# A change to a kernel

A Trainium2 kernel in raw Bass. Each change is traced through the code before it is run; then its result is given, and at the end why.

## The kernel

This version passes the check below. Parts that the changes do not touch are left out, as marked.

~~~python
from contextlib import ExitStack
import concourse.bass as bass
from concourse import mybir
F32 = mybir.dt.float32
BF16 = mybir.dt.bfloat16
U32 = mybir.dt.uint32
I32 = mybir.dt.int32
ALU = mybir.AluOpType
ACT = mybir.ActivationFunctionType
AX = mybir.AxisListType.X
P = 128
B, SEQ, D = 8, 256, 256
TILES = B * SEQ // P
SPARE = 4
KC = D // P
CTX = 77
H, HD, PAD = 16, 16, 32
# ... lines 18 to 22 left out
E_ROUTED, E_ALL, EH = 8, 10, 128
# ... lines 24 to 65 left out
SCALARS = ["alpha", "theta", "s_in", "s_k", "cn_b4", "gc_b3", "ar"]
MASKS = [("self", 512), ("keyA", 512), ("keyC", 512), ("swa0", 2 * (MEM + P)), ("swa1", 512),
         ("swam", 2 * MEM)]
def Bag(**things):
    return type("Bag", (), things)
def places(fields):
    at, out = 0, {}
# ... lines 73 to 78 left out
class SignalPool:
    def __init__(self, nc, ctx):
        self.nc, self.ctx, self.sems, self.raised, self.own = nc, ctx, {}, {}, {}
# ... lines 82 to 86 left out
    def lanes(self, name, n):
        sems = self.sems.setdefault(name, [])
        while len(sems) < n:
            sems.append(self.ctx.enter_context(self.nc.semaphore(f"{name}_{len(sems)}")))
        self.raised.setdefault(name, [0, 0])
        return sems
class Signals:
    def __init__(self, pool, stage, trips, lanes, ahead=(), **per):
        self.stage, self.trips, self.lanes, self.per = stage, trips, lanes, per
        at = {n: pool.called(stage, n) for n in per}
        self.sems = {n: pool.lanes(at[n], lanes) for n in per}
        self.before = [(sem, value) for n in ("done", "zT") if n in pool.sems
                       for sem, value in zip(pool.sems[n], pool.raised[n]) if value]
        self.base = {n: list(pool.raised[at[n]]) for n in per}
        for n, k in per.items():
            for lane in range(lanes):
                pool.raised[at[n]][lane] += trips * k + (n in ahead)
        self.ends = [pool.raised["done"][lane] for lane in (0, 1)]
    def up(self, name, lane=0):
        return self.sems[name][lane], 1
    def at(self, name, lane, trip, n):
        k = self.per[name]
        assert n <= k, (self.stage, name, n, k)
        return self.sems[name][lane], trip * k + (self.base[name][lane] + n)
class Chain:
    def __init__(self, eng, sig, lane, trip, name="dve_step"):
        self.eng, self.sig, self.lane, self.trip, self.name, self.n = eng, sig, lane, trip, name, 0
    def link(self, ins):
        self.n += 1
        ins.then_inc(*self.sig.up(self.name, self.lane))
        self.eng.wait_ge(*self.sig.at(self.name, self.lane, self.trip, self.n))
    def close(self):
        assert self.n == self.sig.per[self.name], (self.sig.stage, self.n)
# ... lines 120 to 122 left out
class Carve:
    def __init__(self, tensor, size):
        self.tensor, self.size, self.at = tensor, size, 0
    def take(self, *shape, dt=None):
        n = 1
        for s in shape:
            n *= s
        words = n if dt is None else (n + 1) // 2
        ap = self.tensor[:, self.at:self.at + words]
        self.at += words
        assert self.at <= self.size, (self.at, self.size)
        if dt is not None:
            ap = ap.bitcast(dt)
        if len(shape) == 2:
            ap = ap.rearrange("p (a b) -> p a b", a=shape[0])
        if len(shape) == 3:
            ap = ap.rearrange("p (a b c) -> p a b c", a=shape[0], b=shape[1])
        return ap
def enter(k, eng, sig):
    for sem, value in sig.before:
        eng.wait_ge(sem, value)
    sem, value = k.loaded[sig.stage]
    if value:
        eng.wait_ge(sem, value)
def hold(k, eng, name):
    eng.sem_inc(k.held[name], 1)
def x_of(k, trip, lane, lanes=2):
    return k.xs[:, bass.ts(trip * lanes + (lane + SPARE // 2), 2), :]
def bank(k, lane, i):
    return k.ps[:, 4 * lane + i, :]
def banks(k, lane, i, n):
    return k.ps[:, 4 * lane + i:4 * lane + i + n, :]
def w_of(k, stage, name, rows=None):
    at, n = k.pack[stage][name]
    ap = k.slot[stage][:, at:at + n]
    return ap if rows is None else ap.rearrange("p (r n) -> p r n", r=rows)
def row_of(k, stage, name):
    at, n = k.rows[stage][name]
    return k.rowslot[stage][0:1, at:at + n]
def spread_of(k, stage, name):
    at, n = k.spread[stage][name]
    return k.slot[stage][:, at:at + n]
def col_of(k, name, c=0, parts=P):
    at, _ = k.colpos[name]
    return k.cols[0:parts, at + c:at + c + 1]
def scalar_of(k, name, parts=P):
    i = SCALARS.index(name)
    return k.scalars[0:parts, i:i + 1]
def mask_of(k, name):
    at, n = k.maskpos[name]
# ... lines 173 to 178 left out
    for _ in range(3):
# ... lines 180 to 185 left out
        ins = v.bn_stats(st[:, 6 * t:6 * t + 6], src[:, t, :])
# ... lines 187 to 189 left out
        ins = v.bn_aggr(st[:, 12 + 2 * t:14 + 2 * t], st[:, 6 * t:6 * t + 6])
# ... lines 191 to 194 left out
        ins = v.tensor_scalar(dst[:, t, :], src[:, t, :], st[:, 12 + 2 * t:13 + 2 * t], st[:, 18 + t:19 + t],
                              ALU.subtract, ALU.mult)
    return ins
def norms_plan(k, stage):
    earlier = STAGES[STAGES.index(stage) - 1]
    fresh = 0 if earlier in k.stats_ready else {"L0_attn": TILES, "L3_attn": 2}.get(stage, 4)
    return Bag(sig=Signals(k.signals, stage, 1, 1, dve_step=2 + (fresh > 0) + RSQRT_STEPS),
               fresh=fresh, ready=k.stats_ready.get(earlier))
def stats_vector(k, dve, sig, lane, trip, lanes=2):
# ... lines 204 to 210 left out
    ch = Chain(dve, s.sig, 0, 0)
# ... lines 212 to 214 left out
        ins = v.bn_stats(of(t), k.xs[:, SPARE + t, :])
# ... lines 216 to 221 left out
        ins = v.bn_aggr(k.norm[:, t, :], of(t))
# ... lines 223 to 228 left out
    norm, rstd = k.norm[:, tiles, :], k.rstd[:, tiles]
    for t in (0, 1):
        ins = k.nc.vector.tensor_scalar(dst[:, t, :], x[:, t, :], norm[:, t, 0:1], rstd[:, t:t + 1], ALU.subtract,
                                        ALU.mult)
    return ins
def ln_vector(k, dve, sig, lane, trip, buf):
    dve.wait_ge(*sig.at("done", lane, trip, 0))
    hold(k, dve, "vector")
    ln_apply(k, trip, lane, 2, buf.z).then_inc(*sig.up("z", lane))
def transpose_z_tensor(k, pe, sig, lane, trip, src, out):
    for c in range(KC):
        for t in (0, 1):
            ins = k.nc.tensor.transpose(out[:, (2 * c + t) * P:(2 * c + t + 1) * P], src[:, t, c * P:(c + 1) * P],
                                        k.ident[:, :])
    return ins
def products(k, out, pairs, row=None, start=True):
    n = len(pairs) + (row is not None)
    for i, (lhsT, rhs) in enumerate(pairs):
        ins = k.nc.tensor.matmul(out, lhsT, rhs, start=start and i == 0, stop=i == n - 1)
    if row is not None:
        ins = k.nc.tensor.matmul(out, k.ones[0:1, 0:out.shape[0]], row, start=False, stop=True)
    return ins
def proj_feature(k, out, w, src, cols, n):
    return products(k, out, [(w[:, c, cols:cols + n], src[:, c, :]) for c in range(KC)])
def proj_token(k, out, src, t, w, row=None, kc=KC):
    return products(k, out, [(src[:, c, t:t + P], w[:, c, :]) for c in range(kc)], row)
def zT_tensor(k, pe, sig, trip, bufs, at=1):
    for lane, buf in enumerate(bufs):
        pe.wait_ge(*sig.at("z", lane, trip, 1))
        transpose_z_tensor(k, pe, sig, lane, trip, buf.z, bank(k, lane, at)).then_inc(*sig.up("zT_ps", lane))
def zT_scalar(k, act, sig, trip, bufs, at=1):
    for lane, buf in enumerate(bufs):
# ... lines 261 to 263 left out
def lane_buffers(k, lanes=2):
    c = Carve(k.arena, k.arena_size)
    bufs = []
    for _ in range(lanes):
        bufs.append(Bag(z=c.take(2, D), zT=c.take(KC, SEQ), st=c.take(22)))
    return c, bufs
LO, HI = 0, 4
def narrow(p, causal, w="", wide=False):
    return Bag(p=p, causal=causal, rounds=3 if causal else 2, nk=P if causal else CTX, w=w, wide=wide,
               vw=PAD if wide else VW, scale=1.0 / 16.0 if wide else 0.25)
def step(a, n, at):
    return Bag(a=a, n=n, at=at % 2)
def narrow_signals(a):
    per = dict(kv_ps=1, kv=1, q_ps=1, q=1, s_ps=a.rounds, top=a.rounds, part=4, mT_ps=1, mT=1, t_ps=a.rounds,
               prob=a.rounds, o_ps=2, raw=2, back_ps=1, rec=1, o=1)
    if a.causal:
        per.update(z=1, zT_ps=1, zT=1, k_ps=1, k=1)
    return {a.p + name: n for name, n in per.items()}
def narrow_buffers(c, st, causal, zs=1):
    keys = 2 * (SEQ if causal else CTX)
    return Bag(stage=st, z=[c.take(2, D) for _ in range(zs)], zT=c.take(KC, SEQ), qT=[c.take(KC, SEQ) for _ in (0, 1)],
               kT=[c.take(KC, keys) for _ in (0, 1)], v=[c.take(1 + causal, H, VW) for _ in (0, 1)],
               m=c.take(2, 4, 4), rest=c.take(2, 4, 4), parts=c.take(2, 4, PAD, dt=BF16), mT=c.take(SEQ, dt=BF16),
               prob=c.take(4, 4 * SEQ), prob1=c.take(4, 512 * causal), raw=c.take(4, SEQ), rec=c.take(2, H),
               o=c.take(2, D))
def keys_of(s, u):
    return s.kT[u.at][:, :, 0:2 * (SEQ if u.a.causal else CTX)]
def after(eng, s, u, name, i=1):
# ... lines 292 to 295 left out
def x_at(k, n):
    return k.xs[:, SPARE + 2 * n:SPARE + 2 * n + 2, :]
# ... lines 298 to 336 left out
    src = k.ps[:, HI:HI + 4, :]
    if not u.a.causal:
        out, src = s.m[:, r], src[:, :, 0:4 * CTX].rearrange("p i (j f) -> p i j f", j=4)
    elif r == 0:
        out, src = s.m[:, 0], src.rearrange("p i (j f) -> p i j f", j=4)
    else:
        out, src = s.m[:, 1, :, 2 * r - 2:2 * r], src.rearrange("p i (j f) -> p i j f", j=2)
# ... lines 344 to 347 left out
    part = lambda i: s.parts[:, :, :, i:12:3]
    done = s.sig.up(u.a.p + "part")
# ... lines 350 to 357 left out
def turn_tops_tensor(k, pe, s, u, b, at=0):
# ... lines 359 to 361 left out
        ins = k.nc.tensor.transpose(out[:, t * P:(t + 1) * P], s.parts[:, t].rearrange("p i r -> p (i r)"),
                                    k.identb[:, :])
    ins.then_inc(*s.sig.up(u.a.p + "mT_ps"))
def turn_tops_scalar(k, act, s, u, b, at=0):
# ... lines 366 to 389 left out
        ins = turned_pair(k, s, u, r, every, slice(0, CTX), 0, True)
# ... lines 391 to 398 left out
        ins = turned_pair(k, s, u, r - 1, every, first, 0, False)
# ... lines 400 to 415 left out
        at = j % 2 * SEQ
# ... lines 417 to 478 left out
        ins = proj_feature(k, k.ps[:, b, c * SEQ:(c + 1) * SEQ], w_of(k, s.stage, "wk" + u.a.w, KC), s.zT, c * P, P)
# ... lines 480 to 487 left out
        ins = proj_token(k, k.ps[:, b, t * D:(t + 1) * D], s.zT, t * P, w_of(k, s.stage, "wv" + u.a.w, KC))
# ... lines 489 to 496 left out
        ins = proj_feature(k, k.ps[:, b, c * SEQ:(c + 1) * SEQ], w_of(k, s.stage, "wq" + u.a.w, KC), src, c * P, P)
# ... lines 498 to 501 left out
        ins = k.nc.scalar.activation(s.qT[u.at][:, c, :], k.ps[:, b, c * SEQ:(c + 1) * SEQ], ACT.Identity,
                                     bias=col_of(k, f"{s.stage}_bq{u.a.w}", c))
# ... lines 504 to 506 left out
    turn_tensor(k, s.z[u.n % len(s.z)], k.ps[:, b, :]).then_inc(*s.sig.up(u.a.p + "zT_ps"))
# ... lines 508 to 514 left out
        ins = k.nc.vector.tensor_scalar(s.z[u.n % len(s.z)][:, t % 2, :], k.xs[:, SPARE + t, :], k.norm[:, t, 0:1],
                                        k.rstd[:, t:t + 1], ALU.subtract, ALU.mult)
# ... lines 517 to 1467 left out
def fp8_plan(k):
# ... lines 1469 to 1473 left out
    w = Bag(q=c.take(KC, D, dt=BF16), u=c.take(KC * D), power=c.take(KC * D), near=c.take(KC * D),
                        scale=c.take(1), **{n: c.take(2) for n in ("r", "rh", "rl", "sh", "sl", "e", "part", "r1", "r2")})
    norms = norms_plan(k, "L1_ffn")
    prep = Signals(k.signals, "L1_ffn", 1, 1, dve_step=k.steps["fp8_prep"], done=1)
    sig = Signals(k.signals, "L1_ffn", B // 2, 2, z=1, zT_ps=1, zT=1, q=1, out_ps=1, done=1,
                  dve_step=k.steps["L1_ffn"])
# ... lines 1480 to 1497 left out
def L1_ffn_vector(k, dve, s):
# ... lines 1499 to 1509 left out
    with dve.Fori(0, sig.trips) as trip:
        chains = [Chain(dve, sig, lane, trip) for lane in (0, 1)]
# ... lines 1512 to 1529 left out
GROUPS = NH1 // 4
# ... lines 1531 to 1533 left out
LAG, PROBS = 3, 5
# ... lines 1535 to 1553 left out
def rows_of_part(k, s, eng, n, i, queues):
    rows = s.moved.sems["rows"][0]
    part, qrows, krows = s.parts[0:NH1, i], s.qrows[n % 2], s.krows[n % 2]
# ... lines 1557 to 1574 left out
def group_scores_tensor(k, pe, s, n, g):
    mm, r, base = k.nc.tensor.matmul, g // 4, 3 * (g % 2)
# ... lines 1577 to 1590 left out
def group_prob_scalar(k, act, s, n, g):
# ... lines 1592 to 1595 left out
    base = 3 * (g % 2)
    k.nc.scalar.activation(s.prob[at % PROBS], k.ps[:, base:base + 3, :].rearrange("p b f -> p (b f)"), ACT.Exp,
                           scale=NH1 ** -0.5).then_inc(*s.sig.up("prob"))
# ... lines 1599 to 1610 left out
def group_values_tensor(k, pe, s, n, g):
    mm, v1, prob, b = k.nc.tensor.matmul, s.v1, s.prob[(n * GROUPS + g) % PROBS], 6 + n % 2
# ... lines 1613 to 1759 left out
def step_split_vector(k, dve, s, n, i):
    v, done, part = k.nc.vector, s.sig.up("split"), s.sig.up("parts")
# ... lines 1762 to 1856 left out
def put_vector(k, dve, s, n, half):
# ... lines 1858 to 1862 left out
    part = slice(8 * half, 8 * half + 8)
# ... lines 1864 to 1877 left out
SC = SLOTS // P
SH_HALF = SLOTS // 2
def memory_plan(k):
# ... lines 1881 to 1912 left out
    s.memory = sig(B, m_ps=4, m_sg=4, mT=4, swaT_ps=1, swaT=1, om_ps=1, om=1, omT_ps=1, omT=1, g1_ps=1, g1=1, g2_ps=1,
                   g2=1, gated=1, merged=1, part=1, done=1, stats=1)
# ... lines 1915 to 2250 left out
def memory_hidden_scalar(k, act, s, n, i):
# ... lines 2252 to 2254 left out
    for c in (2 * i, 2 * i + 1):
        ins = k.nc.scalar.activation(s.mT[n % 2][:, c, :], k.ps[:, 4 + i, c % 2 * SEQ:(c % 2 + 1) * SEQ], ACT.Sigmoid,
                                     bias=s.b1[:, c:c + 1])
# ... lines 2258 to 2523 left out
def slots_plan(k):
    c, bufs = lane_buffers(k, 1)
# ... lines 2526 to 2534 left out
    g = Bag(st=c.take(2, 6), mv=c.take(2, 2), var=c.take(2), rstd=c.take(2), t=c.take(2), z=c.take(2, D), zn=c.take(2, D),
            zT=c.take(KC, SEQ), a=c.take(KC, SEQ), b=c.take(KC, SEQ), c=c.take(KC, SEQ), prod=c.take(KC, SEQ),
            sum=c.take(KC, SEQ), ones=c.take(SEQ))
    norms = norms_plan(k, "L2_ffn")
    prep = Signals(k.signals, "L2_ffn", 1, 1, se=1, seT_ps=1, seT=1, dve_step=k.steps["slots_prep"])
    sig = Signals(k.signals, "L2_ffn", B, 1, z=1, zT_ps=1, zT=1, lT_ps=1, ex=1, l=1, l_ps=1, cmax=1, comb=1,
                  disp=1, dispT_ps=1, dispT_a=1, dispT_v=1, slots_ps=1, slots=1, combT_ps=1, combT_a=1, combT_v=1,
                  hid_ps=16, hid=16, proc_ps=2, proc=2, out_ps=1, slotted=1, dve_step=k.steps["L2_ffn"],
# ... lines 2543 to 2709 left out
def gelu_scalar(k, act, s, e, half, first, last):
    for j in range(first, last):
# ... lines 2712 to 2714 left out
        k.nc.scalar.activation(s.buf.hT[:, j, :], k.ps[:, 4 + j % 2, :], ACT.Gelu).then_inc(*s.sig.up("hid"))
def scan_z_scalar(k, act, s, n):
    act.wait_ge(*s.sig.at("g_zT_ps", 0, n, 1))
    for c in range(KC):
        ins = k.nc.scalar.activation(s.g.zT[:, c, :], k.ps[:, 7, c * SEQ:(c + 1) * SEQ], ACT.Identity,
                                     bias=col_of(k, "L3_attn_be", c), scale=col_of(k, "L3_attn_g", c))
# ... lines 2721 to 2734 left out
def L2_ffn_scalar(k, act, s):
# ... lines 2736 to 2738 left out
    act.wait_ge(*s.prep.at("seT_ps", 0, 0, 1))
    for c in range(KC):
        ins = a(buf.seT[:, c, :], flat(k.ps[:, 2 * c:2 * c + 2, :]), ACT.Copy, scale=col_of(k, "L2_ffn_gs", c))
    ins.then_inc(*s.prep.up("seT"))
    for step in range(B + 2):
# ... lines 2744 to 2746 left out
        if f is not None:
            act.wait_ge(*sig.at("zT_ps", 0, f, 1))
# ... lines 2749 to 2756 left out
        if f is not None:
            act.wait_ge(*sig.at("l", 0, f, 1))
            for i in range(SC):
                ins = a(buf.ex[:, i, :], buf.l[:, i * SEQ:(i + 1) * SEQ], ACT.Exp,
                        bias=buf.m[:, i:i + 1], accum_out=buf.m[:, SC + i:SC + i + 1])
# ... lines 2762 to 2764 left out
        if f is not None:
            act.wait_ge(*sig.at("cmax", 0, f, 1))
            comb = buf.l.rearrange("p (t n) -> p t n", t=2)
            for t in (0, 1):
                ins = a(comb[:, t, :], flat(k.ps[:, 2 * t:2 * t + 2, :]), ACT.Exp,
                        bias=buf.m[:, 2 * SC + t:2 * SC + t + 1], accum_out=buf.m[:, 2 * SC + 2 + t:2 * SC + 3 + t])
# ... lines 2771 to 2773 left out
        if f is not None:
            act.wait_ge(*sig.at("dispT_ps", 0, f, 1))
            a(buf.disp[:, 0, :], flat(k.ps[:, 0:2, :]), ACT.Copy).then_inc(*sig.up("dispT_a"))
        if e is not None:
            gelu_scalar(k, act, s, e, 1, 4, 8)
        if f is not None:
            act.wait_ge(*sig.at("slots_ps", 0, f, 1))
            for c in range(KC):
                ins = a(buf.slotsT[:, c, :], flat(k.ps[:, 2 * c:2 * c + 2, :]), ACT.Copy,
                        scale=col_of(k, "L2_ffn_gx", c))
# ... lines 2784 to 2787 left out
            a(flat(buf.combT[:, 0:SC // 2, :]), flat(k.ps[:, 0:2, :]), ACT.Copy).then_inc(*sig.up("combT_a"))
# ... lines 2789 to 2844 left out
def L2_ffn_vector(k, dve, s):
    sig, buf, v = s.sig, s.buf, k.nc.vector
    flat = lambda ap: ap.rearrange("p b f -> p (b f)")
    prep = Chain(dve, s.prep, 0, 0)
# ... lines 2849 to 2852 left out
    rms_vector(k, prep, buf.slots, buf.slots, buf.out, buf.norm, SC).then_inc(*s.prep.up("se"))
    dve.wait_ge(*s.prep.at("seT", 0, 0, 1))
    prep.close()
    for step in range(B + 2):
        e, f, n = in_steps(step - 1), in_steps(step), in_steps(step - 2)
        if f is not None:
# ... lines 2859 to 2863 left out
            rms_vector(k, ch, buf.z, buf.zn, buf.sq, buf.norm, 2).then_inc(*sig.up("z"))
# ... lines 2865 to 2867 left out
        if f is not None:
# ... lines 2869 to 2877 left out
            v.tensor_reduce(buf.m[:, 2 * SC:2 * SC + 2], k.ps[:, 0:4, :].rearrange("p (t h) f -> p t (h f)", t=2), AX,
# ... lines 2879 to 2892 left out
        if e is not None:
            dve.wait_ge(*sig.at("out_ps", 0, e, 1))
            hold(k, dve, "vector")
            x = x_at(k, e)
# ... lines 2897 to 2900 left out
        if f is not None:
# ... lines 2902 to 2905 left out
            ch.link(v.reciprocal(buf.rec, buf.m[:, 2 * SC + 2:2 * SC + 4]))
            ch.close()
FW = 2 * HD
def features_plan(k):
    st = "L3_xattn"
    c = Carve(k.arena, k.arena_size)
    s = Bag(stage=st, z=[c.take(2, D)], zT=c.take(KC, SEQ), qT=[c.take(4, SEQ) for _ in (0, 1)],
            kT=[c.take(4, CTX) for _ in (0, 1)], v=[c.take(1, H, FW) for _ in (0, 1)], vz=c.take(D), m=c.take(2, 4, 4),
            rest=c.take(2, 4, 4), parts=c.take(2, 4, PAD, dt=BF16), mT=c.take(SEQ, dt=BF16), prob=c.take(4, 4 * SEQ),
            raw=c.take(4, SEQ), sums=c.take(SEQ), rec=c.take(2, 4, 4), o=c.take(2, H * FW), oT=c.take(4, SEQ),
            pick_sum=c.take(4, PAD), bias=c.take(1), norms=norms_plan(k, st))
# ... lines 2917 to 2923 stand in the diff
def features_k_tensor(k, s, u, b):
    ctxT, wf = k.ctxT[:, :, u.n * CTX:(u.n + 1) * CTX], w_of(k, s.stage, "wf", 4)
    for c in range(4):
        ins = k.nc.tensor.matmul(k.ps[:, b, c * CTX:(c + 1) * CTX], wf[:, c, :], ctxT[:, c // 2, :], start=True,
                                 stop=True)
    ins.then_inc(*s.sig.up("k_ps"))
def features_v_tensor(k, s, u, b):
    ctxT, wv = k.ctxT[:, :, u.n * CTX:(u.n + 1) * CTX], w_of(k, s.stage, "wv", KC)
    products(k, k.ps[0:CTX, b, 0:D], [(ctxT[:, c, :], wv[:, c, :]) for c in range(KC)]).then_inc(*s.sig.up("v_ps"))
def features_q_tensor(k, s, u, b):
    wf = w_of(k, s.stage, "wf", 4)
    for c in range(4):
        half = slice(c % 2 * 64, (c % 2 + 1) * 64)
# ... lines 2937 to 2939 left out
def features_sums_tensor(k, s, u, b):
# ... lines 2941 to 2945 left out
    ins.then_inc(*s.sig.up("sum_ps"))
def features_q_scalar(k, act, s, u, b):
    after(act, s, u, "q_ps")
    k.nc.scalar.activation(s.qT[u.at].rearrange("p (c f) q -> p f c q", f=2),
                           k.ps[:, b:b + 2, :].rearrange("p f (c q) -> p f c q", c=2), ACT.Exp,
                           scale=col_of(k, "sign"), bias=s.bias).then_inc(*s.sig.up("q"))
def features_k_scalar(k, act, s, u, b):
    after(act, s, u, "k_ps")
    k.nc.scalar.activation(flat(s.kT[u.at]), k.ps[:, b, 0:4 * CTX], ACT.Exp, scale=col_of(k, "sign"), bias=s.bias)\
        .then_inc(*s.sig.up("k"))
def features_v_scalar(k, act, s, u):
    v, vz = s.v[u.at][0:CTX, 0], cut(s.vz[0:CTX], h=H)
    after(act, s, u, "vz")
    k.nc.scalar.activation(v[:, :, 0:HD], vz, ACT.Exp)
    k.nc.scalar.activation(v[:, :, HD:FW], vz, ACT.Exp, scale=-1.0).then_inc(*s.sig.up("kv"))
def features_v_vector(k, dve, s, u, b):
# ... lines 2962 to 2964 left out
    k.nc.vector.tensor_tensor(s.vz[0:CTX], k.ps[0:CTX, b, 0:D], spread_of(k, s.stage, "bv")[0:CTX], ALU.add)\
        .then_inc(*s.sig.up("vz"))
# ... lines 2967 to 2983 left out
def L3_xattn_tensor(k, pe, s):
    enter(k, pe, s.sig)
    pe.wait_ge(*s.ready.at("signed", 0, 0, 1))
# ... lines 2987 to 2993 left out
    for p in range(B + 1):
# ... lines 2995 to 3005 left out
        if last:
# ... lines 3007 to 3010 left out
            ins.then_inc(*s.sig.up("sumT_ps"))
# ... lines 3012 to 3018 left out
        if last:
            after(pe, s, last, "o")
            wide_turn_tensor(k, s, 0).then_inc(*s.sig.up("oT_ps"))
# ... lines 3022 to 3028 left out
        if last:
            after(pe, s, last, "oT")
            token_out_tensor(k, s, s.oT, w_of(k, s.stage, "fc", 4), 1, 4).then_inc(*s.sig.up("out_ps"))
        if now:
            pair_outputs_tensor(k, pe, s, now, last, 0)
def L3_xattn_scalar(k, act, s):
    enter(k, act, s.sig)
    act.wait_ge(*s.ready.at("signed", 0, 0, 1))
# ... lines 3037 to 3040 left out
    for p in range(B + 1):
        now, last, _, soon, _ = neighbours(s.steps, p)
        if last:
            pair_raw_scalar(k, act, s, last, 1)
            act.wait_ge(*s.sig.at("sum_ps", 0, last.n, 1))
            k.nc.scalar.activation(s.sums, k.ps[:, 2, 0:SEQ], ACT.Copy).then_inc(*s.sig.up("sum"))
# ... lines 3047 to 3053 left out
        if last:
            after(act, s, last, "oT_ps")
            k.nc.scalar.activation(flat(s.oT), k.ps[:, 0:2, :].rearrange("p b f -> p (b f)"), ACT.Copy)\
                .then_inc(*s.sig.up("oT"))
# ... lines 3058 to 3065 left out
def L3_xattn_vector(k, dve, s):
    v = k.nc.vector
    enter(k, dve, s.sig)
    v.memset(s.parts, 0.0)
    v.memset(s.pick_sum, 0.0)
    v.tensor_tensor(s.bias, col_of(k, "L3_xattn_bf"), col_of(k, "sign"), ALU.mult).then_inc(*s.ready.up("zeros"))
    dve.wait_ge(*s.ready.at("zeros", 0, 0, 1))
    for j in range(4):
        ins = v.memset(s.pick_sum[:, j, j:j + 1], 1.0)
    ins.then_inc(*s.ready.up("signed"))
    norms_vector(k, dve, s.norms)
# ... lines 3077 to 3084 left out
            split_tops_vector(k, dve, s, now)
        if last:
            features_mean_vector(k, dve, s, last, 2)
        if soon:
            features_v_vector(k, dve, s, soon, 2)
        if later:
            turned_z_vector(k, dve, s, later, soon)
        if last:
            batch_done_vector(k, dve, s, last.n, 1)
def L3_xattn_gpsimd(k, pool, s):
    enter(k, pool, s.sig)
# ... lines 3096 to 3261 stand in the diff
        sb = lambda name, shape, dt=F32: ctx.enter_context(nc.sbuf_tensor(name, shape, dt))
        k = Bag(nc=nc, pack={}, rows={}, spread={}, slot={}, rowslot={}, loaded={}, steps=STEPS, stats_ready={})
        sizes = {}
        for st in STAGES:
            k.pack[st], n = places(PACKS[st])
            _, m = places(ROWS[st])
            spread, d = places([(name, D) for name in SPREAD.get(st, [])])
            k.spread[st] = {name: (at + n + m, w) for name, (at, w) in spread.items()}
            sizes[st] = (n, m, d)
        in_slot = lambda st: sizes[st][0] + sizes[st][2] + (sizes[st][1] if st != STAGES[0] else 0)
        slot_size = [max(in_slot(st) for st in STAGES[i::2]) for i in (0, 1)]
# ... lines 3273 to 3276 left out
        for st in STAGES:
            k.rows[st] = {name: (at + row_start[st], w) for name, (at, w) in places(ROWS[st])[0].items()}
        slots = [sb(f"weights_{i}", [P, slot_size[i]]) for i in (0, 1)]
        for i, st in enumerate(STAGES):
            k.slot[st] = slots[i % 2]
            k.rowslot[st] = slots[i % 2 if i else 1]
        k.xs = sb("x", [P, SPARE + TILES + SPARE, D])
        k.norm, k.stats = sb("norm", [P, TILES + SPARE, 2]), sb("stats", [P, (SPARE + TILES) * 6])
        k.rstd = sb("rstd", [P, TILES + SPARE])[:, :]
        k.var, k.newton = (sb(n, [P, TILES])[:, :] for n in ("var", "newton"))
        k.ctxT = sb("ctxT", [P, KC, B * CTX])
        k.ident, k.identb = sb("ident", [P, P]), sb("identb", [P, P], BF16)
# ... lines 3289 to 3293 left out
        k.scalars = sb("scalars", [P, len(SCALARS)])
# ... lines 3295 to 3297 left out
        k.arena_size = ARENA
        k.arena = sb("arena", [P, ARENA])
# ... lines 3300 to 3324 left out
        ends = {st: [(sem, value) for sem, value in zip(s[st].sig.sems["done"], s[st].sig.ends) if value]
# ... lines 3326 to 3336 left out
        def _(sp):
            def load(st):
                i = STAGES.index(st)
                if i >= 2:
                    for sem, value in ends[STAGES[i - 2]]:
                        sp.wait_ge(sem, value)
                n, m, _ = sizes[st]
                sem, _ = k.loaded[st]
                if n:
                    sp.dma_start(k.slot[st][:, 0:n], a["w_" + st][:, :]).then_inc(sem, 16)
# ... lines 3347 to 3352 left out
            sp.dma_start(k.xs[:, SPARE:SPARE + TILES, :], a["x"].rearrange("t p d -> p t d")).then_inc(x_loaded, 16)
# ... lines 3354 to 3356 left out
            sp.dma_start(first.z_mem[0:MEM, :], a["mem"][:, :]).then_inc(k.mem_loaded, 16)
            sp.dma_start(first.b12[0:3, :], a["b12"].unsqueeze(0).broadcast_to([3, HID + D])).then_inc(k.mem_loaded, 16)
            sp.dma_start(first.b2_all, a["b12"][HID:HID + D].unsqueeze(0).broadcast_to([P, D]))\
                .then_inc(k.mem_loaded, 16)
            for tile, name in constants:
                dst = tile[:, :, :] if name == "ctxT" else tile[:, :]
                src = a[name].rearrange("(c p) t -> p c t", p=P) if name == "ctxT" else a[name][:, :]
                sp.dma_start(dst, src).then_inc(const_loaded, 16)
            sp.dma_start(k.scalars[:, :], a["scalars"].broadcast_to([P, len(SCALARS)])).then_inc(const_loaded, 16)
            sp.dma_start(k.fp8_bias, a["fp8_bias"].unsqueeze(0).broadcast_to([P, D])).then_inc(const_loaded, 16)
# ... lines 3367 to 3421 left out
def layouts(i):
# ... lines 3423 to 3497 left out
    put(st, cn1=chunks(g(st, "cn_w1")), cn2=chunks(g(st, "cn_w2")), cn3=low(g(st, "cn_w3")), cn4=low(g(st, "cn_w4")),
        gc1=chunks(g(st, "gc_w1")), gc2=low(g(st, "gc_w2")), gc3=low(g(st, "gc_w3")))
# ... lines 3500 to 3552 left out
~~~

## The check

Each version is built for the chip and then run in the instruction-level simulator with its race detector on. The run must end, and the outputs must be finite and agree with the reference within bounds. A version can fail by a data race, a semaphore race, a deadlock, NaN or inf, wrong values, a read of memory that it has not written, or a refusal by the build. The simulator fills memory that was never written with NaN and refuses most reads of bytes that still belong to an earlier tile.

## Change 1, to the kernel above

~~~diff
--- before.py
+++ after.py
@@ -2917,7 +2917,8 @@
     a = narrow("", False, "", True)
     s.steps = [step(a, n, n) for n in range(B)]
     s.sig = Signals(k.signals, st, B, 1, z=1, zT_ps=1, zT=1, oT_ps=1, oT=1, out_ps=1, biased=1, done=1, stats=1, k_ps=1,
-                    k=1, v_ps=1, vz=1, sum_ps=1, sum=1, sumT_ps=1, **narrow_signals(a))
+                    k=1, v_ps=1, vz=1, sum_ps=1, sum=1, sumT_ps=1,
+                    **{name: n for name, n in narrow_signals(a).items() if name != "kv_ps"})
     s.ready = Signals(k.signals, st, 1, 1, signed=1, zeros=1)
     k.stats_ready[st] = s.sig.at("stats", 0, B - 1, 1)
     return s
@@ -3096,166 +3097,246 @@
     for n in range(B):
         bias_gpsimd(k, pool, s, n, "z", "fcb")
 CYCLES = 3
-GN = 4
+DUO = 2 * SEQ
+DUOS = B // 2
+UNITS = CYCLES * DUOS
 def coupling_plan(k):
-    c, bufs = lane_buffers(k)
-    for buf in bufs:
-        buf.o = [buf.z, c.take(2, D)]
-        buf.gT, buf.g1, buf.g2, buf.g2b, buf.gf = c.take(KC), c.take(1), c.take(1), c.take(P), c.take(1)
-        buf.h1, buf.h2, buf.h3, buf.tf = c.take(KC, SEQ), c.take(SEQ), c.take(SEQ), c.take(2)
-        buf.c0, buf.cp, buf.cn = c.take(2), c.take(2), c.take(2)
-    w = Bag(half_b=c.take(2), ar=c.take(3), zeros=c.take(P))
-    norms = norms_plan(k, "L3_ffn")
-    prep = Signals(k.signals, "L3_ffn", 1, 1, done=1)
-    sig = Signals(k.signals, "L3_ffn", B // 2, 2, z=1, g_ps=GN, gT=GN, oT_ps=CYCLES, oT=CYCLES,
-                  hid_ps=3 * CYCLES, hid=3 * CYCLES, tf_ps=CYCLES, tf=CYCLES, turn=CYCLES, done=1, stored=16,
-                  dve_step=k.steps["L3_ffn"])
-    return Bag(norms=norms, bufs=bufs, w=w, prep=prep, sig=sig)
+    st = "L3_ffn"
+    c = Carve(k.arena, k.arena_size)
+    s = Bag(stage=st, norms=norms_plan(k, st), z=[c.take(4, D) for _ in range(DUOS)],
+            oT=[c.take(KC, DUO) for _ in range(DUOS)], h1=[c.take(KC, DUO) for _ in (0, 1)], h2=c.take(DUO),
+            h3=c.take(DUO), th=c.take(DUO), c=c.take(2, SEQ), turn=[c.take(KC, SEQ) for _ in (0, 1)],
+            sums=c.take(KC, B), g1=c.take(B), g2=c.take(B), gf=c.take(B), base=c.take(B), cn4=c.take(P), gc3=c.take(P),
+            half_b=c.take(2), range_=c.take(2), tenth=c.take(1))
+    s.sig = Signals(k.signals, st, B, 1, back_ps=1, done=1, stored=16)
+    s.ready = Signals(k.signals, st, 1, 1, consts=1, g_ps=3, g=3, base=1)
+    s.start = Signals(k.signals, st, DUOS, 1, z=1, zT_ps=1, zT=1, zT_v=1, sums=1)
+    s.unit = Signals(k.signals, st, UNITS, 1, h1_ps=2, h1=2, h2_ps=1, h2=1, h3_ps=1, h3=1, tf_ps=1, tf=1, coupling=2,
+                     product=2, turned=2)
+    return s
+def duo_xs(k, p):
+    return k.xs[:, SPARE + 4 * p:SPARE + 4 * p + 4, :]
+def turn_banks(p):
+    return (6, 7) if p % 2 == 0 else (4, 5)
+def duo_zT_tensor(k, pe, s, p):
+    pe.wait_ge(*s.start.at("z", 0, p, 1))
+    if p >= 2:
+        pe.wait_ge(*s.start.at("zT", 0, p - 2, 1))
+        pe.wait_ge(*s.start.at("zT_v", 0, p - 2, 1))
+    for c in range(KC):
+        for t in range(4):
+            ins = k.nc.tensor.transpose(k.ps[:, turn_banks(p)[c], t * P:(t + 1) * P],
+                                        s.z[p][:, t, c * P:(c + 1) * P], k.ident[:, :])
+    ins.then_inc(*s.start.up("zT_ps"))
+def first_hidden_tensor(k, pe, s, u, c):
+    p, w = u % DUOS, w_of(k, s.stage, "cn1", KC)
+    if c == 0 and u < DUOS:
+        pe.wait_ge(*s.start.at("zT", 0, p, 1))
+        pe.wait_ge(*s.start.at("zT_v", 0, p, 1))
+    elif c == 0:
+        pe.wait_ge(*s.unit.at("turned", 0, u - DUOS, 2))
+    if u:
+        pe.wait_ge(*s.unit.at("h1", 0, u - 1, c + 1))
+    products(k, k.ps[:, c, :], [(w[:, i, c * P:(c + 1) * P], s.oT[p][:, i, :]) for i in range(KC)])\
+        .then_inc(*s.unit.up("h1_ps"))
+def second_hidden_tensor(k, pe, s, u):
+    w = w_of(k, s.stage, "cn2", KC)
+    pe.wait_ge(*s.unit.at("h1", 0, u, 2))
+    if u:
+        pe.wait_ge(*s.unit.at("h2", 0, u - 1, 1))
+    products(k, k.ps[:, 2, :], [(w[:, i, :], s.h1[u % 2][:, i, :]) for i in range(KC)]).then_inc(*s.unit.up("h2_ps"))
+def third_hidden_tensor(k, pe, s, u):
+    pe.wait_ge(*s.unit.at("h2", 0, u, 1))
+    if u:
+        pe.wait_ge(*s.unit.at("h3", 0, u - 1, 1))
+    products(k, k.ps[0:64, 3, :], [(w_of(k, s.stage, "cn3"), s.h2)]).then_inc(*s.unit.up("h3_ps"))
+def local_coupling_tensor(k, pe, s, u):
+    pe.wait_ge(*s.unit.at("h3", 0, u, 1))
+    if u:
+        pe.wait_ge(*s.unit.at("tf", 0, u - 1, 1))
+    products(k, k.ps[:, 4, :], [(s.cn4[0:64], s.h3[0:64])]).then_inc(*s.unit.up("tf_ps"))
+def global_net_tensor(k, pe, s, i):
+    if i == 0:
+        w = w_of(k, s.stage, "gc1", KC)
+        pe.wait_ge(*s.start.at("sums", 0, DUOS - 1, 1))
+        ins = products(k, k.ps[:, 7, 0:B], [(w[:, c, :], s.sums[:, c, :]) for c in range(KC)])
+    elif i == 1:
+        pe.wait_ge(*s.ready.at("g", 0, 0, 1))
+        ins = products(k, k.ps[0:64, 7, B:2 * B], [(w_of(k, s.stage, "gc2"), s.g1)])
+    else:
+        pe.wait_ge(*s.ready.at("g", 0, 0, 2))
+        ins = products(k, k.ps[:, 7, 2 * B:3 * B], [(s.gc3[0:64], s.g2[0:64])])
+    ins.then_inc(*s.ready.up("g_ps"))
+def tokens_back_tensor(k, pe, s, n):
+    p, h = n // 2, n % 2
+    pe.wait_ge(*s.unit.at("turned", 0, UNITS - DUOS + p, h + 1))
+    if n >= 2:
+        pe.wait_ge(*s.sig.at("done", 0, n - 2, 1))
+    for t in (0, 1):
+        for c in range(KC):
+            ins = k.nc.tensor.transpose(k.ps[:, 6 + h, (KC * t + c) * P:(KC * t + c + 1) * P],
+                                        s.oT[p][:, c, (2 * h + t) * P:(2 * h + t + 1) * P], k.ident[:, :])
+    ins.then_inc(*s.sig.up("back_ps"))
 def L3_ffn_tensor(k, pe, s):
-    sig, mm, st = s.sig, k.nc.tensor.matmul, "L3_ffn"
-    enter(k, pe, sig)
-    gc1, gc2, gc3 = w_of(k, st, "gc1", KC), w_of(k, st, "gc2"), w_of(k, st, "gc3")
-    cn1, cn2, cn3, cn4 = w_of(k, st, "cn1", KC), w_of(k, st, "cn2", KC), w_of(k, st, "cn3"), w_of(k, st, "cn4")
-    with pe.Fori(0, sig.trips) as trip:
-        def net(i):
-            for lane, buf in enumerate(s.bufs):
-                g = bank(k, lane, 3)
-                pe.wait_ge(*(sig.at("gT", lane, trip, i) if i else sig.at("z", lane, trip, 1)))
-                if i == 0:
-                    for c in range(KC):
-                        ins = products(k, g[:, c:c + 1], [(buf.z[:, t, c * P:(c + 1) * P], col_of(k, "mean"))
-                                                          for t in (0, 1)])
-                elif i == 1:
-                    ins = products(k, g[:, 4:5], [(gc1[:, c, :], buf.gT[:, c:c + 1]) for c in range(KC)])
-                elif i == 2:
-                    ins = products(k, g[0:64, 8:9], [(gc2, buf.g1)])
-                else:
-                    ins = products(k, g[:, 12:13], [(buf.g2b[0:64, :], gc3[0:64, :])])
-                ins.then_inc(*sig.up("g_ps", lane))
-        net(0)
-        for i in range(CYCLES):
-            for lane, buf in enumerate(s.bufs):
-                if i:
-                    pe.wait_ge(*sig.at("turn", lane, trip, i))
-                transpose_z_tensor(k, pe, sig, lane, trip, buf.o[i % 2], bank(k, lane, 0))\
-                    .then_inc(*sig.up("oT_ps", lane))
-            if i == 0:
-                net(1)
-            for lane, buf in enumerate(s.bufs):
-                pe.wait_ge(*sig.at("oT", lane, trip, i + 1))
-                for c in range(KC):
-                    ins = proj_feature(k, bank(k, lane, 1)[:, c * SEQ:(c + 1) * SEQ], cn1, buf.zT, c * P, P)
-                ins.then_inc(*sig.up("hid_ps", lane))
-            if i == 0:
-                net(2)
-            for lane, buf in enumerate(s.bufs):
-                pe.wait_ge(*sig.at("hid", lane, trip, 3 * i + 1))
-                proj_feature(k, bank(k, lane, 2)[:, 0:SEQ], cn2, buf.h1, 0, P).then_inc(*sig.up("hid_ps", lane))
-            if i == 0:
-                net(3)
-            for lane, buf in enumerate(s.bufs):
-                pe.wait_ge(*sig.at("hid", lane, trip, 3 * i + 2))
-                products(k, bank(k, lane, 0)[0:64, 0:SEQ], [(cn3, buf.h2)]).then_inc(*sig.up("hid_ps", lane))
-            for lane, buf in enumerate(s.bufs):
-                pe.wait_ge(*sig.at("hid", lane, trip, 3 * i + 3))
-                if i == 0:
-                    pe.wait_ge(*sig.at("gT", lane, trip, GN))
-                for t in (0, 1):
-                    ins = products(k, bank(k, lane, 3)[:, t:t + 1], [(buf.h3[0:64, t * P:(t + 1) * P], cn4[0:64, :])])
-                ins.then_inc(*sig.up("tf_ps", lane))
+    enter(k, pe, s.sig)
+    duo_zT_tensor(k, pe, s, 0)
+    pe.wait_ge(*s.ready.at("consts", 0, 0, 1))
+    first_hidden_tensor(k, pe, s, 0, 0)
+    duo_zT_tensor(k, pe, s, 1)
+    first_hidden_tensor(k, pe, s, 0, 1)
+    duo_zT_tensor(k, pe, s, 2)
+    duo_zT_tensor(k, pe, s, 3)
+    for u in range(1, UNITS + 3):
+        if u < UNITS:
+            first_hidden_tensor(k, pe, s, u, 0)
+        if u == 2:
+            global_net_tensor(k, pe, s, 1)
+        if 0 <= u - 2 < UNITS:
+            if u == 2:
+                global_net_tensor(k, pe, s, 2)
+            local_coupling_tensor(k, pe, s, u - 2)
+        if u - 1 < UNITS:
+            second_hidden_tensor(k, pe, s, u - 1)
+        if UNITS - DUOS <= u - 3:
+            for h in (0, 1):
+                tokens_back_tensor(k, pe, s, 2 * (u - 3 - UNITS + DUOS) + h)
+        if u < UNITS:
+            first_hidden_tensor(k, pe, s, u, 1)
+        if u - 1 < UNITS:
+            third_hidden_tensor(k, pe, s, u - 1)
+        if u == 1:
+            global_net_tensor(k, pe, s, 0)
+def first_gelu_scalar(k, act, s, u, c):
+    act.wait_ge(*s.unit.at("h1_ps", 0, u, c + 1))
+    k.nc.scalar.activation(s.h1[u % 2][:, c, :], k.ps[:, c, :], ACT.Gelu, bias=col_of(k, "L3_ffn_cb1", c))\
+        .then_inc(*s.unit.up("h1"))
+def second_gelu_scalar(k, act, s, u):
+    act.wait_ge(*s.unit.at("h2_ps", 0, u, 1))
+    k.nc.scalar.activation(s.h2, k.ps[:, 2, :], ACT.Gelu, bias=col_of(k, "L3_ffn_cb2")).then_inc(*s.unit.up("h2"))
+def third_gelu_scalar(k, act, s, u):
+    act.wait_ge(*s.unit.at("h3_ps", 0, u, 1))
+    k.nc.scalar.activation(s.h3[0:64], k.ps[0:64, 3, :], ACT.Gelu, bias=col_of(k, "L3_ffn_cb3", 0, 64))\
+        .then_inc(*s.unit.up("h3"))
+def local_coupling_scalar(k, act, s, u):
+    act.wait_ge(*s.unit.at("tf_ps", 0, u, 1))
+    if u:
+        act.wait_ge(*s.unit.at("coupling", 0, u - 1, 2))
+    k.nc.scalar.activation(s.th, k.ps[:, 4, :], ACT.Tanh, bias=s.half_b[:, 0:1], scale=0.5).then_inc(*s.unit.up("tf"))
+def duo_zT_scalar(k, act, s, p):
+    act.wait_ge(*s.start.at("zT_ps", 0, p, 1))
+    k.nc.scalar.activation(s.oT[p][:, 0, :], k.ps[:, turn_banks(p)[0], :], ACT.Copy).then_inc(*s.start.up("zT"))
+def global_net_scalar(k, act, s, i):
+    act.wait_ge(*s.ready.at("g_ps", 0, 0, i + 1))
+    if i == 0:
+        ins = k.nc.scalar.activation(s.g1, k.ps[:, 7, 0:B], ACT.Gelu, bias=col_of(k, "L3_ffn_gb1"), scale=1.0 / SEQ)
+    elif i == 1:
+        ins = k.nc.scalar.activation(s.g2[0:64], k.ps[0:64, 7, B:2 * B], ACT.Gelu, bias=col_of(k, "L3_ffn_gb2", 0, 64))
+    else:
+        ins = k.nc.scalar.activation(s.gf, k.ps[:, 7, 2 * B:3 * B], ACT.Tanh, bias=s.half_b[:, 1:2], scale=0.5)
+    ins.then_inc(*s.ready.up("g"))
 def L3_ffn_scalar(k, act, s):
-    sig, a = s.sig, k.nc.scalar.activation
-    enter(k, act, sig)
-    with act.Fori(0, sig.trips) as trip:
-        def net(i):
-            for lane, buf in enumerate(s.bufs):
-                g = bank(k, lane, 3)
-                act.wait_ge(*sig.at("g_ps", lane, trip, i + 1))
-                if i == 0:
-                    ins = a(buf.gT, g[:, 0:KC], ACT.Copy)
-                elif i == 1:
-                    ins = a(buf.g1, g[:, 4:5], ACT.Gelu, bias=col_of(k, "L3_ffn_gb1"))
-                elif i == 2:
-                    ins = a(buf.g2b[0:64, :], g[0:64, 8:9].broadcast_to([64, P]), ACT.Gelu,
-                            bias=col_of(k, "L3_ffn_gb2", 0, 64))
-                else:
-                    ins = a(buf.gf, g[:, 12:13], ACT.Tanh, bias=s.w.half_b[:, 1:2], scale=0.5)
-                ins.then_inc(*sig.up("gT", lane))
-        net(0)
-        for i in range(CYCLES):
-            for lane, buf in enumerate(s.bufs):
-                act.wait_ge(*sig.at("oT_ps", lane, trip, i + 1))
-                a(buf.zT.rearrange("p c t -> p (c t)"), bank(k, lane, 0), ACT.Copy).then_inc(*sig.up("oT", lane))
-            if i == 0:
-                net(1)
-            for lane, buf in enumerate(s.bufs):
-                act.wait_ge(*sig.at("hid_ps", lane, trip, 3 * i + 1))
-                for c in range(KC):
-                    ins = a(buf.h1[:, c, :], bank(k, lane, 1)[:, c * SEQ:(c + 1) * SEQ], ACT.Gelu,
-                            bias=col_of(k, "L3_ffn_cb1", c))
-                ins.then_inc(*sig.up("hid", lane))
-            if i == 0:
-                net(2)
-            for lane, buf in enumerate(s.bufs):
-                act.wait_ge(*sig.at("hid_ps", lane, trip, 3 * i + 2))
-                a(buf.h2, bank(k, lane, 2)[:, 0:SEQ], ACT.Gelu, bias=col_of(k, "L3_ffn_cb2"))\
-                    .then_inc(*sig.up("hid", lane))
-            if i == 0:
-                net(3)
-            for lane, buf in enumerate(s.bufs):
-                act.wait_ge(*sig.at("hid_ps", lane, trip, 3 * i + 3))
-                a(buf.h3[0:64, :], bank(k, lane, 0)[0:64, 0:SEQ], ACT.Gelu, bias=col_of(k, "L3_ffn_cb3", 0, 64))\
-                    .then_inc(*sig.up("hid", lane))
-            for lane, buf in enumerate(s.bufs):
-                act.wait_ge(*sig.at("tf_ps", lane, trip, i + 1))
-                a(buf.tf, bank(k, lane, 3)[:, 0:2], ACT.Tanh, bias=s.w.half_b[:, 0:1], scale=0.5)\
-                    .then_inc(*sig.up("tf", lane))
+    enter(k, act, s.sig)
+    act.wait_ge(*s.ready.at("consts", 0, 0, 1))
+    duo_zT_scalar(k, act, s, 0)
+    first_gelu_scalar(k, act, s, 0, 0)
+    duo_zT_scalar(k, act, s, 1)
+    first_gelu_scalar(k, act, s, 0, 1)
+    duo_zT_scalar(k, act, s, 2)
+    duo_zT_scalar(k, act, s, 3)
+    for u in range(1, UNITS + 2):
+        if u < UNITS:
+            first_gelu_scalar(k, act, s, u, 0)
+        if u == 2:
+            global_net_scalar(k, act, s, 1)
+            global_net_scalar(k, act, s, 2)
+        if u >= 2:
+            local_coupling_scalar(k, act, s, u - 2)
+        if u - 1 < UNITS:
+            second_gelu_scalar(k, act, s, u - 1)
+        if u < UNITS:
+            first_gelu_scalar(k, act, s, u, 1)
+        if u - 1 < UNITS:
+            third_gelu_scalar(k, act, s, u - 1)
+        if u == 1:
+            global_net_scalar(k, act, s, 0)
+def duo_z_vector(k, s, p):
+    v = k.nc.vector
+    for t in range(4):
+        ins = v.tensor_scalar(s.z[p][:, t, :], duo_xs(k, p)[:, t, :], k.norm[:, 4 * p + t, 0:1],
+                              k.rstd[:, 4 * p + t:4 * p + t + 1], ALU.subtract, ALU.mult)
+    ins.then_inc(*s.start.up("z"))
+def duo_zT_vector(k, dve, s, p):
+    dve.wait_ge(*s.start.at("zT_ps", 0, p, 1))
+    k.nc.vector.tensor_copy(s.oT[p][:, 1, :], k.ps[:, turn_banks(p)[1], :]).then_inc(*s.start.up("zT_v"))
+def duo_sums_vector(k, dve, s, p):
+    dve.wait_ge(*s.start.at("zT", 0, p, 1))
+    dve.wait_ge(*s.start.at("zT_v", 0, p, 1))
+    k.nc.vector.tensor_reduce(s.sums[:, :, 2 * p:2 * p + 2], s.oT[p].rearrange("p c (n q) -> p c n q", n=2), AX, ALU.add)\
+        .then_inc(*s.start.up("sums"))
+def twist_vector(k, dve, s, u, h):
+    v, p = k.nc.vector, u % DUOS
+    at, coupling, turn = slice(h * SEQ, (h + 1) * SEQ), s.c[:, h, :], s.turn[h]
+    if h == 0:
+        dve.wait_ge(*s.unit.at("tf", 0, u, 1))
+    if u:
+        dve.wait_ge(*s.unit.at("turned", 0, u - 1, h + 1))
+    v.tensor_scalar(coupling, s.th[:, at], s.range_[:, 1:2], s.base[:, 2 * p + h:2 * p + h + 1], ALU.mult, ALU.add)\
+        .then_inc(*s.unit.up("coupling"))
+    dve.wait_ge(*s.unit.at("coupling", 0, u, h + 1))
+    if u >= DUOS:
+        dve.wait_ge(*s.unit.at("turned", 0, u - DUOS, h + 1))
+    v.tensor_tensor(turn, s.oT[p][:, :, at], coupling.unsqueeze(1).broadcast_to([P, KC, SEQ]), ALU.mult)\
+        .then_inc(*s.unit.up("product"))
+    dve.wait_ge(*s.unit.at("product", 0, u, h + 1))
+    v.tensor_tensor(s.oT[p][:, 0, at], s.oT[p][:, 0, at], turn[:, 1, :], ALU.add)
+    v.tensor_tensor(s.oT[p][:, 1, at], s.oT[p][:, 1, at], turn[:, 0, :], ALU.subtract).then_inc(*s.unit.up("turned"))
+def tokens_back_vector(k, dve, s, n):
+    x = x_at(k, n)
+    dve.wait_ge(*s.sig.at("back_ps", 0, n, 1))
+    k.nc.vector.tensor_tensor(x, x, k.ps[:, 6 + n % 2, :].rearrange("p (t d) -> p t d", t=2), ALU.add)\
+        .then_inc(*s.sig.up("done"))
 def L3_ffn_vector(k, dve, s):
-    v, sig, w = k.nc.vector, s.sig, s.w
-    enter(k, dve, s.prep)
+    v = k.nc.vector
+    enter(k, dve, s.sig)
     norms_vector(k, dve, s.norms)
-    b4, b3 = scalar_of(k, "cn_b4"), scalar_of(k, "gc_b3")
-    v.tensor_scalar(w.half_b[:, 0:1], b4, 0.5, None, ALU.mult)
-    v.tensor_scalar(w.half_b[:, 1:2], b3, 0.5, None, ALU.mult)
-    v.tensor_scalar(w.ar[:, 0:1], scalar_of(k, "ar"), 0.7, None, ALU.mult)
-    v.tensor_scalar(w.ar[:, 1:2], scalar_of(k, "ar"), 0.3, None, ALU.mult).then_inc(*s.prep.up("done"))
-    enter(k, dve, sig)
-    with dve.Fori(0, sig.trips) as trip:
-        chains = [Chain(dve, sig, lane, trip) for lane in (0, 1)]
-        for lane, buf in enumerate(s.bufs):
-            ln_vector(k, dve, sig, lane, trip, buf)
-        for lane, buf in enumerate(s.bufs):
-            ch = chains[lane]
-            dve.wait_ge(*sig.at("gT", lane, trip, GN))
-            ch.link(v.tensor_scalar(buf.c0[:, 0:1], buf.gf, w.ar[:, 0:1], 0.1, ALU.mult, ALU.add))
-        for i in range(CYCLES):
-            for lane, buf in enumerate(s.bufs):
-                ch = chains[lane]
-                o, n = buf.o[i % 2], buf.o[(i + 1) % 2]
-                dve.wait_ge(*sig.at("tf", lane, trip, i + 1))
-                ch.link(v.tensor_scalar(buf.cp, buf.tf, w.ar[:, 1:2], buf.c0[:, 0:1], ALU.mult, ALU.add))
-                ch.link(v.tensor_scalar(buf.cn, buf.cp, -1.0, None, ALU.mult))
-                q = D // 4
-                for t in (0, 1):
-                    for j, (src, c) in enumerate(((2, buf.cp), (3, buf.cn), (0, buf.cn), (1, buf.cp))):
-                        ins = v.scalar_tensor_tensor(n[:, t, j * q:(j + 1) * q], o[:, t, src * q:(src + 1) * q],
-                                                     c[:, t:t + 1], o[:, t, j * q:(j + 1) * q], ALU.mult, ALU.add)
-                ins.then_inc(*sig.up("turn", lane))
-        for lane, buf in enumerate(s.bufs):
-            x = x_of(k, trip, lane)
-            dve.wait_ge(*sig.at("turn", lane, trip, CYCLES))
-            v.tensor_tensor(x, x, buf.o[CYCLES % 2], ALU.add).then_inc(*sig.up("done", lane))
-            chains[lane].close()
+    duo_z_vector(k, s, 0)
+    v.tensor_scalar(s.half_b[:, 0:1], scalar_of(k, "cn_b4"), 0.5, None, ALU.mult)
+    v.tensor_scalar(s.half_b[:, 1:2], scalar_of(k, "gc_b3"), 0.5, None, ALU.mult)
+    for half, sign in ((slice(0, 64), 1.0), (slice(64, 128), -1.0)):
+        v.memset(s.tenth[half], 0.1 * sign)
+        for i, part in enumerate((0.7, 0.3)):
+            v.tensor_scalar(s.range_[half, i:i + 1], k.scalars[half, SCALARS.index("ar"):SCALARS.index("ar") + 1],
+                            part * sign, None, ALU.mult)
+    v.tensor_copy(s.cn4[0:64], w_of(k, s.stage, "cn4")[0:64].broadcast_to([64, P]))
+    v.tensor_copy(s.gc3[0:64], w_of(k, s.stage, "gc3")[0:64].broadcast_to([64, P])).then_inc(*s.ready.up("consts"))
+    duo_z_vector(k, s, 1)
+    duo_zT_vector(k, dve, s, 0)
+    duo_z_vector(k, s, 2)
+    duo_zT_vector(k, dve, s, 1)
+    duo_z_vector(k, s, 3)
+    for p in range(2):
+        duo_sums_vector(k, dve, s, p)
+    for p in range(2, DUOS):
+        duo_zT_vector(k, dve, s, p)
+        duo_sums_vector(k, dve, s, p)
+    dve.wait_ge(*s.ready.at("g", 0, 0, 3))
+    dve.wait_ge(*s.ready.at("consts", 0, 0, 1))
+    v.tensor_scalar(s.base, s.gf, s.range_[:, 0:1], s.tenth[:, 0:1], ALU.mult, ALU.add).then_inc(*s.ready.up("base"))
+    dve.wait_ge(*s.ready.at("base", 0, 0, 1))
+    for u in range(UNITS):
+        for h in (0, 1):
+            twist_vector(k, dve, s, u, h)
+        if UNITS - DUOS < u:
+            for h in (0, 1):
+                tokens_back_vector(k, dve, s, 2 * (u - 1 - UNITS + DUOS) + h)
+    for h in (0, 1):
+        tokens_back_vector(k, dve, s, B - 2 + h)
 def store_sync(k, sp, s, out):
-    with sp.Fori(0, s.sig.trips) as trip:
-        for lane in (0, 1):
-            sp.wait_ge(*s.sig.at("done", lane, trip, 1))
-            sp.dma_start(out[bass.ts(trip * 2 + lane, 2), :, :].rearrange("t p d -> p t d"), x_of(k, trip, lane))\
-                .then_inc(s.sig.sems["stored"][lane], 16)
-    for lane in (0, 1):
-        sp.wait_ge(*s.sig.at("stored", lane, s.sig.trips - 1, 16))
-STEPS = dict(fp8_prep=26, L1_ffn=11, slots_prep=13, L2_ffn=16,
-             L3_ffn=7)
+    for n in range(B):
+        sp.wait_ge(*s.sig.at("done", 0, n, 1))
+        sp.dma_start(out[2 * n:2 * n + 2, :, :].rearrange("t p d -> p t d"), x_at(k, n)).then_inc(s.sig.sems["stored"][0], 16)
+    sp.wait_ge(*s.sig.at("stored", 0, B - 1, 16))
+STEPS = dict(fp8_prep=26, L1_ffn=11, slots_prep=13, L2_ffn=16)
 def build(nc, a):
     ctx = ExitStack()
     with ctx:
~~~

### Trace

1. The diff in order.
 - `features_plan`: drops `kv_ps` from the L3_xattn signals.
 - `coupling_plan`: replaces the lane buffers with arena tensors `z`, `oT`, `h1`, `h2`, `h3`, `th`, `c`, `turn` and small ones, plus four `Signals` groups.
 - Tensor code: banks 0,1 (h1), 2 (h2), 3 (h3), 4 (coupling), 6,7 or 4,5 (zT), 7 (global net), 6,7 (tokens back).
 - Scalar and vector code: the matching gelu, tanh, copies and the rotation in feature-major layout.
 - `store_sync`: 8 unrolled DMAs on one semaphore. `STEPS` loses `L3_ffn`.

2. `kv_ps`. Printed xattn code raises `v_ps`, then `vz`, then `kv`: `features_v_tensor` ends in `up("v_ps")` and `features_v_scalar` in `up("kv")`. A declared name adds `trips * k` to `pool.raised` even with no increment, so dropping an unused one corrects the ledger. Does the new stage reuse an xattn name? Yes, `back_ps`: `s.sig` starts from a base that includes xattn's 8. If xattn never raised it, the first `back_ps` wait would hang. The lines that turn xattn's `raw` back are left out. Its buffers `raw` (feature-major) and `o=c.take(2, H * FW)` (token-major) show that such a turn exists, but which name it raises is not printed. `SignalPool.called` is left out as well. This stays a residual doubt.

3. Space. z 4·1024 = 4096 words, oT 4096, h1 2048, h2+h3+th 1536, c 512, turn 1024, sums 16, g1/g2/gf/base 32, cn4+gc3 256, the rest 5: 13621 words. ARENA is not printed, so no total against a limit can be formed. Carve asserts it. The xattn plan takes about 12.9 thousand words, so the size is of the usual order.

4. Startup order. DVE: z0, consts, z1, zT_v0, z2, zT_v1, z3, sums0, sums1, zT_v2, sums2, zT_v3, sums3. PE: zT0 (z≥1), consts, h1(0,0) after zT and zT_v of 0, zT1, h1(0,1), zT2 (waits zT, zT_v of 0), zT3 (those of 1). ACT: consts, copy0, gelu(0,0), copy1, gelu(0,1), copy2, copy3. DVE's zT_v1 needs PE's zT1, which needs z1 and h1(0,0), and both are earlier. z3 comes after zT_v1, and PE's zT3 needs both. No cycle.

5. Bank reuse. zT2 overwrites 6,7 only after both readers of p=0. Bank 4 holds zT3's chunk 0, read by ACT. Can the coupling matmul of unit 0 hit it? It waits `h3` of unit 0, raised by an ACT instruction queued after copy3, and ScalarE is a strict FIFO. Bank 7: global net 0 waits `sums` of p=3, which DVE issues after zT_v2 and which itself needs zT_v3. Global nets 1 and 2 write columns 8:16 and 16:24 of bank 7 only after `g`≥1 and ≥2, so ACT is not reading it then. Their start flags clear bits, not data, per the Trainium skill's PSUM page, and those groups are already closed.

6. Steady state, u=2. PE: h1(2,0) after `h1`≥3, global 1, global 2, coupling(0), h2(1), h1(2,1), h3(1). ACT: gelu(2,0), g1→g2, g2→gf, tanh(0), gelu2(1), gelu(2,1), gelu3(1). PE's global 2 waits `g`≥2, raised by ACT from `g_ps`≥2. ACT's third needs `g_ps`≥3. They interleave cleanly. Global net 0 ends loop 1 on PE, and ACT's part ends its loop 1 too.

7. SBUF overwrites. gelu(u,0) rewrites `h1[u%2]`, and its wait on `h1_ps` of loop u lies after h2(u-2), which PE issued in loop u-1. Matmuls complete in program order. `h2` is rewritten after `h2_ps`(u), which is behind h3(u-1) on PE. `h3` is rewritten after `h3_ps`(u), behind coupling(u-1) in the same loop. `th` is rewritten after `coupling`(u-1)≥2. All close.

8. Rotation. Does DVE write `oT[p]` while PE reads it? twist(u) waits `tf`(u), which descends from both h1 products of u. PE's h1(u≥4) waits `turned`(u-4, 2). On DVE, coupling, product and the adds are each joined by a wait. The two final adds touch chunk 0 and chunk 1 separately, and the second add reads `turn[:, 0]`, which the first does not change. `range_`, `tenth` and `base` are waited for by `consts`≥1 and `base`≥1 before their pointer reads.

9. Values. Old: n0=o0+c·o2, n1=o1−c·o3, n2=o2−c·o0, n3=o3+c·o1. New: chunk 0 holds quarters 0,1 and chunk 1 holds 2,3, and the coefficient is +c on partitions 0:64 and −c on 64:128. Chunk 0 += c·chunk 1 gives o0+c·o2 and o1−c·o3. Chunk 1 −= c·chunk 0 gives o2−c·o0 and o3+c·o1. Equal. The base is sign·(0.7·ar·gf+0.1), and the local part sign·0.3·ar·th. cn4 spread over 128 stationary columns gives every partition the same dot product. The mean becomes a sum with `scale=1.0 / SEQ` ahead of the bias, which is equivalent if column `mean` holds 1/256, whose fill is not printed. The reduce runs before any twist, since base needs `g`≥3.

10. Tail. PE u=11: h1(11,0), coupling(9), h2(10), back 0,1 (turned(8)), h1(11,1), h3(10). DVE u=9: twist(9), then back 0,1. twist(9) needs coupling(9), queued before back 0. PE u=12: coupling(10), h2(11), back 2,3 (done(0), done(1)), h3(11). u=13: coupling(11), back 4,5. u=14: back 6,7 (done(4), done(5)), which DVE raises after twist(11). ACT runs to u=13 and issues tanh(11). DVE ends with n=6,7. Each stage runs 12 units and 8 batches, so counts match.

11. Back layout: column block 2t+c holds token tile t, chunk c, read as `(t d)`, correct. Bank 6+h equals 6+n%2. Bank 7's last ACT reader, gf, precedes `base` and so `turned`.

12. Store: `stored` reaches 8·16 = 128 above its base, and the final wait asks 7·16+16 = 128. The shared count matters only for partial values, and none is waited on. `done`(n) is raised by the add that writes x.

13. Operands. GpSimd touches no PSUM. DVE adds take one PSUM input. Each matmul covers 512 fp32, one bank. Half-partition writes start at 0 and 64. Tile index 4p+t reaches 15. `enter` precedes DVE's reads of cn4 and gc3. The dropped `hold` only raised `k.held`, on which no printed line waits.

14. Weighing. The riskiest new access is the coupling matmul into bank 4, closed by the `h3` wait behind ACT's copy3. What remains is unseen: xattn's `back_ps` increments, the semaphore total with about a dozen new names, and ARENA. No fault stands in the printed lines, so the forecast is a pass, with a hang from a miscounted base as the main alternative.

Verdict before the run: it passes the check (chance of passing: 83 in 100).

### Result

The version passed the check. It also gave the right result on a Trainium2 chip.

## Why change 1 passed

A near version deadlocked:

~~~text
DeadlockException: Deadlock detected!
simulate(): machine quiescent with 29 timeline(s) still parked — deadlock:
  core 0 I-16448: parked on SemWait { wait: SyncWait { sync_type: semaphore, id: 131, ant_name: Some("of_stage_10_0"), wait_mode: sem_ge_imm, wait_value: Some(58), wait_reg: None }, receive_overhead_ns: 29 }
  core 0 I-20053: parked on SemWait { wait: SyncWait { sync_type: semaphore, id: 127, ant_name: Some("of_stage_9_0"), wait_mode: sem_ge_imm, wait_value: Some(98), wait_reg: None }, receive_overhead_ns: 8 }
[cut]
~~~

From that version to this one:

~~~diff
--- before.py
+++ after.py
@@ -2918,5 +2918,6 @@
     s.steps = [step(a, n, n) for n in range(B)]
     s.sig = Signals(k.signals, st, B, 1, z=1, zT_ps=1, zT=1, oT_ps=1, oT=1, out_ps=1, biased=1, done=1, stats=1, k_ps=1,
-                    k=1, v_ps=1, vz=1, sum_ps=1, sum=1, sumT_ps=1, **narrow_signals(a))
+                    k=1, v_ps=1, vz=1, sum_ps=1, sum=1, sumT_ps=1,
+                    **{name: n for name, n in narrow_signals(a).items() if name != "kv_ps"})
     s.ready = Signals(k.signals, st, 1, 1, signed=1, zeros=1)
     k.stats_ready[st] = s.sig.at("stats", 0, B - 1, 1)
~~~

`Signals` adds `trips * k` to `pool.raised` for every declared name, whether or not an instruction raises it, and a later stage's waits start from that total through `self.base`. The rule comes from this code. The printed cross-attention code raises `v_ps`, `vz` and `kv`, and none of it raises `kv_ps`. The filter `if name != "kv_ps"` is the near version's only difference. With `kv_ps=1` and `B` = 8 trips, the ledger ran 8 ahead of the real count.

A later stage that got the same semaphore then waited for values never reached. The message shows waits parked on `of_stage_10_0` at 58 and `of_stage_9_0` at 98. Those names suggest that `pool.called`, left out, hands out numbered semaphores shared between stages. Which wait is the first victim, and which is only downstream, is not named; likely one is an `L3_ffn` wait on the slot that `kv_ps` had.

The kernel before the change also declared `kv_ps` and passed. Likely no wait of its smaller last stage fell on that slot, while the new stage declares 23 names in four groups.

Inside the new stage the order holds too. The coupling matmul enters bank 4 only after `s.unit.at("h3", 0, u, 1)`, raised by ScalarE behind its copy of that bank, and the in-place rotation waits for `tf`, which follows both first-layer products.

The trace in hindsight. The forecast was right. Step 2 decided it: a declared but unraised name inflates `pool.raised`, so dropping `kv_ps` "corrects the ledger"; the near run confirms it. Step 13 is false in "Each matmul covers 512 fp32": the global net writes `k.ps[:, 7, 0:B]`, 8 columns, and transposes write 128; all stay inside one bank. Step 2's claim that `back_ps` shares a base with cross-attention's 8 was a guess about left-out `called`. The pass settles that no wait hangs on a miscounted base, that the arena (13621 words) and semaphores fit, and, together with the pass of the kernel before the change, that the `mean` column agrees with `1.0 / SEQ` within the check. Those three, and the dropped `hold`, rested on left-out lines.

To carry over. When a stage is rewritten over a semaphore pool that books increments from declarations, check every declared name of the earlier stages for a matching increment, since an unraised one shifts the base of whichever later signal reuses its semaphore.
